# A change to a kernel

A Trainium2 kernel in raw Bass. Each change is traced through the code before it is run; then its result is given, and at the end why.

## The inputs

From the reference program:

~~~python
kernel_name = 'mk_xattn_ffn_d1_seqx_r4_3b9cda'
~~~

The reference program's inputs, by name, type and shape:

~~~text
x: float32 [8, 256, 512]
ctx_2048: float32 [8, 256, 512]
mask_Bx1x2048_fk1: float32 [8, 1, 512]
L0_xattn_Wq: float32 [256, 256]
L0_xattn_bq: float32 [256]
L0_xattn_Wk: float32 [256, 256]
L0_xattn_bk: float32 [256]
L0_xattn_Wv: float32 [256, 256]
L0_xattn_bv: float32 [256]
L0_ffn_router_w: float32 [8, 512]
L0_ffn_shared_gate: float32 [352, 512]
L0_ffn_shared_up: float32 [352, 512]
L0_ffn_shared_down: float32 [512, 352]
L0_ffn_w_gate: float32 [8, 352, 512]
L0_ffn_w_up: float32 [8, 352, 512]
L0_ffn_w_down: float32 [8, 512, 352]
~~~

## The kernel

This version passes the check below. Parts that the changes do not touch are left out, as marked.

~~~python
import concourse.bass as bass
from concourse import mybir
from contextlib import ExitStack
F32 = mybir.dt.float32
BF = mybir.dt.bfloat16
HF = mybir.dt.float16
U32 = mybir.dt.uint32
I32 = mybir.dt.int32
ALU = mybir.AluOpType
ACT = mybir.ActivationFunctionType
AX = mybir.AxisListType
B = 8
T = 512
NU = 16
NG = 32
NE = 8
NTILE = 39
# ... lines 18 to 26 stand in the diff
    def __init__(self):
        self.items = []
    def at(self, when, emit):
        self.items.append((when, len(self.items), emit))
    def run(self, eng):
        for _, _, emit in sorted(self.items, key=lambda x: x[:2]):
            emit(eng)
class Chain:
    def __init__(self, sem):
        self.sem, self.n = sem, 0
    def step(self, eng, ins):
        ins.then_inc(self.sem, 1)
# ... lines 39 to 48 stand in the diff
    stack = ExitStack()
    with stack:
        def sb(name, shape, dt):
            return stack.enter_context(nc.sbuf_tensor(name, shape, dt))
        def sem(name):
            return stack.enter_context(nc.semaphore(name))
        X = sb("X", [128, 16, T], F32)
        ident = sb("ident", [128, 128], F32)
        identb = sb("identb", [128, 128], BF)
        SW = sb("SW", [128, 4384], F32)
        sgw = SW[:, 0:1440].rearrange("p (k i) -> p k i", k=4)
        suw = SW[:, 1440:2848].rearrange("p (k i) -> p k i", k=4)
        sdw = SW[:, 2848:4384].rearrange("p (k i) -> p k i", k=3)
        YB0 = sb("YB0", [128, 8, T], BF)
        BIG = sb("BIG", [128, 8, 4352], BF)
        big = BIG[:, :, :].rearrange("p e n -> p (e n)")
# ... lines 65 to 70 stand in the diff
        E = sb("E", [128, 4, 4, T], F32)
        CT = sb("CT", [128, 2, 2, T], F32)
        XN = sb("XN", [128, 2, 2, T], F32)
        WP = sb("WP", [128, 3072], F32)
        WQ = WP[:, 0:1536].rearrange("p (a b c) -> p a b c", a=3, b=2)
        PT = WP[:, 1536:2560].bitcast(HF).rearrange("p (a b c) -> p a b c", a=2, b=2)
        ML = sb("ML", [128, 2, 4, T], F32)
        MB, U, A = ML[:, 0, 0:2, :], ML[:, 0, 2:4, :], ML[:, 1, 0:2, :]
        RB, T1 = ML[:, 1, 2, :], ML[:, 1, 3, :]
        bvB = sb("bvB", [128, 256], F32)
        bqkc = sb("bqkc", [128, 4], F32)
# ... lines 82 to 90 stand in the diff
        NT = sb("NT", [8, 2, T], HF)
        SM = sb("SM", [128, 32], F32)
        RC = sb("RC", [128, 32], F32)
        ST6 = sb("ST6", [128, 4, 6], F32)
        MV = sb("MV", [128, 4, 2], F32)
        VE = sb("VE", [128, 4], F32)
        R0 = sb("R0", [128, 4], F32)
        RT = sb("RT", [128, 4], F32)
        RR = sb("RR", [128, 2, 4], F32)
        NMR = sb("NMR", [128, 2, 4], F32)
        iotai = sb("iotai", [128, NTILE], I32)
        iotaf = sb("iotaf", [128, NTILE], F32)
        rev8 = sb("rev8", [128, 8], F32)
# ... lines 104 to 106 left out
        PS = stack.enter_context(nc.psum_tensor("PS", [128, 8, T], F32))
        AVB = 7
        ef = E[:, :, :, :].rearrange("p a b c -> p (a b c)")
# ... lines 110 to 114 left out
        Y = [CT[:, :, :, :].rearrange("p a b n -> p (a b) n"), XN[:, :, :, :].rearrange("p a b n -> p (a b) n")]
# ... lines 116 to 120 left out
        at = [2944]
# ... lines 122 to 130 left out
        LG = table([T], rows=8)
# ... lines 132 to 142 left out
        rv = rev8[:, :].rearrange("p (o a) -> p o a", o=1).broadcast_to([128, 4, 8])
        cf = CT[:, :, :, :].rearrange("p a b n -> p (a b n)").bitcast(BF)
        xf = XN[:, :, :, :].rearrange("p a b n -> p (a b n)").bitcast(BF)
        XS = [cf[:, 1024 * i:1024 * i + 1024].rearrange("p (a n) -> p a n", a=2) for i in range(2)]
        XT = [cf[:, 2048 + 1024 * i:3072 + 1024 * i].rearrange("p (k n) -> p k n", k=4) for i in range(2)]
        YS = [xf[:, 1024 * i:1024 * i + 1024].rearrange("p (a n) -> p a n", a=2) for i in range(2)]
        HT = [xf[:, 2048 + 768 * i:2816 + 768 * i].rearrange("p (k n) -> p k n", k=3) for i in range(2)]
        HE = E[:, 2, 0, 0:384].bitcast(BF).rearrange("p (a n) -> p a n", a=2)
        GB = E[:, 0, 0:4, :].rearrange("p a t -> p (a t)").bitcast(BF).rearrange("p (a t) -> p a t", a=8)
        def qb(u):
            return (u % 3 - 1) % 3
        s = {n: sem(n) for n in (
# ... lines 155 to 163 stand in the diff
        s_pw = [sem(f"pw{i}") for i in range(2)]
# ... lines 165 to 170 stand in the diff
        pe, act, dve, pool, sp = (Queue() for _ in range(5))
        dch, pch = Chain(s["dch"]), Chain(s["pch"])
        ring, mring = [], []
        for g in range(NG):
            for st in range(4):
                for jj in range(2):
                    ring.append((g / 2 + (st + .5 * jj) * IT, ("x", g, st, jj)))
                    for a in range(2):
# ... lines 179 to 187 stand in the diff
        yi = {name: i for i, (_, name) in enumerate(mring)}
        when_at = {name: t for t, name in ring + mring}
        NRING, NMX = len(ring), len(mring)
        def slot(name):
            return 3 + 2 * (zi[name] % 2)
        def take_slot(e, name):
            if zi[name] >= 2:
                e.wait_ge(s["rc"], zi[name] - 1)
        def take_bank(e, name):
            if yi[name] >= 3:
                e.wait_ge(s["mc"], yi[name] - 2)
# ... lines 199 to 222 left out
            def f(e):
                if i == 0:
                    e.wait_ge(s["fz"], 1)
                e.dma_start(xs[256 * i:256 * i + 256].rearrange("(a p) t -> p a t", p=128), YB0[:, 0:2, :])\
                    .then_inc(s["fill"], 16)
# ... lines 228 to 230 left out
        def load_tm(e):
            m8 = mask.rearrange("b (c t) -> b c t", t=32)
            for b in range(B):
                e.dma_start(TM[:, b, :], m8[b:b + 1].broadcast_to([8, 16, 32])).then_inc(s["tm"], 16)
        sp.at(0.3, load_tm)
        for b in range(2, B):
            sp.at(2 * b - 6 + .02, load_x(b))
# ... lines 238 to 241 left out
        sp.at(10.02, load_shared)
        sp.at(-20, sp_setup)
        def load_expert(i):
            def emit(e):
                e.dma_start(BIG[:, i, :], we[i]).then_inc(s["we"], 16)
# ... lines 247 to 255 stand in the diff
            e.affine_select(out=identh, in_=identh, compare_op=ALU.not_equal, fill=1.0, base=0,
                            pattern=[[-1, 128]], channel_multiplier=1).then_inc(s["id"], 1)
            e.memset(ident[:, :], 0.0).then_inc(s["id"], 1)
            e.wait_ge(s["id"], 3)
            e.affine_select(out=ident[:, :], in_=ident[:, :], compare_op=ALU.not_equal, fill=1.0, base=0,
                            pattern=[[-1, 128]], channel_multiplier=1).then_inc(s["id"], 1)
            e.memset(identb[:, :], 0.0).then_inc(s["id"], 1)
            e.wait_ge(s["id"], 5)
            e.affine_select(out=identb[:, :], in_=identb[:, :], compare_op=ALU.not_equal, fill=1.0, base=0,
                            pattern=[[-1, 128]], channel_multiplier=1).then_inc(s["id"], 1)
            e.iota(iotai[:, :], [[1, NTILE]], base=0, channel_multiplier=0).then_inc(s["id"], 1)
            e.wait_ge(s["id"], 7)
            e.tensor_copy(iotaf[:, :], iotai[:, :]).then_inc(s["id"], 1)
            e.wait_ge(s["id"], 8)
            e.tensor_scalar(rev8[:, :], iotaf[:, 0:8], -1.0, 8.0, ALU.mult, ALU.add).then_inc(s["id"], 1)
# ... lines 271 to 273 left out
        def aux_store(e):
            e.wait_ge(s["ax"], 1)
            def q_row(r, p, k):
                e.dma_start(auxq[:, r, :].rearrange("b (c t) -> b c t", t=32), ZP[:, p, k, :]).then_inc(s["axw"], 16)
            def k_row(r, p):
                e.dma_start(auxk[:, r, :].rearrange("b (c t) -> b c t", t=32), ZP[:, p, 2, :]).then_inc(s["axw"], 16)
# ... lines 280 to 285 left out
            k_row(3, 0)
            k_row(4, 1)
            e.dma_start(auxk[:, 0:2, :].rearrange("b r t -> b (r t)"), ef[0:8, 0:512].bitcast(HF))\
                .then_inc(s["axw"], 16)
# ... lines 290 to 295 stand in the diff
            e.wait_ge(s["msk"], 16)
            e.tensor_scalar(Z[:, 0, :], MK[:, :], -1.0, 32000.0, ALU.add, ALU.mult)
            e.tensor_scalar(Z[:, 1, :], MK[:, :], 32000.0, None, ALU.mult)
            dch.step(e, e.tensor_scalar(Z[:, 2, :], MK[:, :], -1.0, 32000.0, ALU.add, ALU.mult))
            dch.step(e, e.tensor_copy(ZP[:, 0, :, :], Z[:, :, :]))
            e.tensor_tensor(ZP[:, 1, :, :], Z[:, :, :], ZP[:, 0, :, :], ALU.subtract).then_inc(s["ax"], 1)
        dve.at(-10.8, dve_aux)
        def norm(n, tA, tP, tB, tN):
            k = 2 if n < 8 else 4
            x0 = 2 * n if n < 8 else 4 * (n - 8)
            def stage_a(e):
# ... lines 307 to 314 left out
                for i in range(k):
                    ins = e.bn_aggr(MV[:, i, :], ST6[:, i, :])
# ... lines 317 to 334 left out
            def normalise(e):
# ... lines 336 to 340 left out
                else:
                    if n >= 10:
                        e.wait_ge(s["gu"], tuse[n - 10] + 1)
                        e.wait_ge(s["ba"], n - 9)
                        e.wait_ge(s["yb"], n - 9)
                    elif n == 8:
                        e.wait_ge(s["mp"], yi["v", 15, 1] + 1)
                        e.wait_ge(s["rp"], zi["k", 15, 1] + 1)
                    else:
                        e.wait_ge(s["rp"], zi["q", 15, 1] + 1)
                    dst = Y[n % 2]
                for i in range(k):
                    ins = e.activation(dst[:, i, :], X[:, x0 + i, :], ACT.Identity,
                                       bias=NMR[:, n % 2, i:i + 1], scale=RR[:, n % 2, i:i + 1])
                ins.then_inc(s["xn"], 1)
            dve.at(tA, stage_a)
            pool.at(tP, stage_p)
# ... lines 358 to 363 stand in the diff
                name = ("qk"[i], w, h)
                cols = slice(256 * h, 256 * h + 256)
                def mm(e):
                    take_slot(e, name)
                    if h == 0:
                        if i == 0:
                            e.wait_ge(s["xn"], b + 1)
                        else:
                            e.wait_ge(s_ct[b % 2], 16 * (b // 2 + 1))
                        if w == 0:
                            e.wait_ge(s["w1"], 16) if i else e.wait_ge(s["w"], 32)
                    for kt in range(2):
                        src = XN[:, b % 2, kt, cols] if i == 0 else CT[:, b % 2, kt, cols]
                        ins = e.matmul(PS[:, slot(name), 0:256], WQ[:, i, kt, 128 * o:128 * o + 128], src,
                                       start=(kt == 0), stop=(kt == 1))
# ... lines 379 to 456 stand in the diff
                e.wait_ge(s_pw[0], 48 * (w + 1))
# ... lines 458 to 475 stand in the diff
                name = ("v", w, j)
                st = 2 * half + j
                bank = yi[name] % 3
                def mm(e):
                    take_bank(e, name)
                    if j == 0:
                        e.wait_ge(s_ct[b % 2], 16 * (b // 2 + 1))
                        if w == 0:
                            e.wait_ge(s["w2"], 16)
                    for kt in range(2):
                        ins = e.matmul(PS[:, bank, 0:256], CT[:, b % 2, kt, 128 * st:128 * st + 128],
                                       WQ[:, 2, kt, :], start=(kt == 0), stop=(kt == 1))
                    ins.then_inc(s["mp"], 1)
# ... lines 489 to 498 left out
                def scale(e):
# ... lines 500 to 506 left out
        def load_ctx(b):
            def emit(e):
                e.wait_ge(s["mp"], yi["v", 2 * b - 3, 1] + 1)
                e.wait_ge(s["rp"], zi["k", 2 * b - 3, 1] + 1)
# ... lines 511 to 514 left out
            sp.at(when_at["v", 2 * b - 3, 1] + .4 * IT, emit)
        def scores_max(g):
            u, j0 = g // 2, 2 * (g % 2)
            for tt in range(4):
                for jj in range(2):
                    for a in range(2):
                        name = ("s", g, tt, jj, a)
# ... lines 522 to 528 stand in the diff
                        def mx(e, tt=tt, jj=jj, a=a, name=name):
                            e.wait_ge(s["mp"], yi[name] + 1)
                            c = 4 * tt + 2 * a + jj
                            e.tensor_reduce(MX[:, g % 2, c:c + 1], PS[:, yi[name] % 3, :], AX.X, ALU.max)\
                                .then_inc(s["mc"], 1)
                        pe.at(when_at[name], mm)
                        dve.at(when_at[name] + DA, mx)
            last = ("s", g, 3, 1, 1)
            def split(e):
                e.wait_ge(s["mc"], yi[last] + 1)
                if g >= 2:
                    e.wait_ge(s["rp"], zi["n", g - 2] + 1)
                top = MX[:, g % 2, :].rearrange("p (t a j) -> p t a j", t=4, a=2)
                p = NMP[:, g % 2, :, :].rearrange("p t (a q j) -> p t a q j", a=2, q=2)
                dch.step(e, e.tensor_scalar(p[:, :, :, 0, :], top, -1 / 32768, None, ALU.mult))
                e.scalar_tensor_tensor(p[:, :, :, 1, :], top, -1 / 32768, p[:, :, :, 0, :], ALU.mult, ALU.subtract)\
                    .then_inc(s["nm"], 1)
# ... lines 546 to 548 left out
            def turn(e):
                take_slot(e, name)
                e.wait_ge(s["nm"], g + 1)
                if g == 0:
                    e.wait_ge(s["id"], 2)
                for tt in range(4):
                    ins = e.transpose(turned[:, 128 * tt:128 * tt + 128], NMP[:, g % 2, tt, :], identh)
                ins.then_inc(s["rp"], 1)
            pe.at(when_at[name], turn)
            def evac(e):
                e.wait_ge(s["rp"], zi[name] + 1)
                if g >= 2:
                    e.wait_ge(s_nl[g % 2], 32 * (g // 2))
                e.activation(NT[:, g % 2, :], turned[:, 0:T], ACT.Copy).then_inc(s["rc"], 1)
# ... lines 563 to 569 stand in the diff
            sp.at(when_at[name] + .3 * IT, place)
        def attend(g):
            u, j0, b = g // 2, 2 * (g % 2), g // 4
            t0 = g / 2
            for st in range(4):
                for jj in range(2):
                    name = ("x", g, st, jj)
                    def mm(e, st=st, jj=jj, name=name):
                        if st == 0 and jj == 0:
                            e.wait_ge(s_nl[g % 2], 32 * (g // 2 + 1))
                        take_slot(e, name)
                        for a in range(2):
                            rows = slice(64 * a, 64 * a + NK)
                            ins = e.matmul(PS[:, slot(name) + a, :],
                                           QK[rows, qb(u), 1, j0 + jj, 128 * st:128 * st + 128],
                                           QK[rows, qb(u), 0, j0 + jj, :], start=True, stop=True)
                        ins.then_inc(s["rp"], 1)
                    pe.at(when_at[name], mm)
                    def ex(e, st=st, jj=jj, name=name):
# ... lines 589 to 594 left out
                        e.activation(E[:, st, 2 * jj:2 * jj + 2, :], PS[:, slot(name):slot(name) + 2, :], ACT.Exp,
                                     scale=1 / 1024).then_inc(s["rc"], 1)
                    act.at(when_at[name] + DA, ex)
                def av(e, st=st):
                    e.wait_ge(s["rc"], zi["x", g, st, 1] + 1)
# ... lines 600 to 606 left out
                    for hh in range(4):
                        ins = e.matmul(PS[32 * hh:32 * hh + 32, AVB, :],
                                       VT[:, b % 2, st, 4 * (g % 4) + hh, :], E[:, st, hh, :],
                                       start=(st == 0), stop=(st == 3))
                    ins.then_inc(s["av"], 1)
                pe.at(t0 + (st + 1.25) * IT, av)
# ... lines 613 to 641 stand in the diff
                if u:
                    e.wait_ge(s["rw"], 16 * u)
                if u == 0:
                    e.wait_ge(s["tm"], 16 * B)
                dch.step(e, e.reciprocal(RC[:, :], SM[:, :]))
                e.tensor_tensor(RC[:, :], RC[:, :], TM[:, b, :], ALU.mult).then_inc(s["rr"], 1)
            dve.at(t0 + 14.9 / 32, recip)
            def spread(e):
# ... lines 650 to 652 left out
                if u:
                    e.wait_ge(s["a"], u)
                e.dma_start(RB[:, :], recs[u].rearrange("(h o c) t -> h o (c t)", o=1, c=16)
                            .broadcast_to([8, 16, T])).then_inc(s["rb"], 16)
# ... lines 657 to 668 stand in the diff
            norm(b, 2 * b - 5 + .70, 2 * b - 5 + .75, 2 * b - 4 + .31, 2 * b - 4 + .40)
# ... lines 670 to 676 stand in the diff
            load_ctx(b)
        for g in range(NG):
            scores_max(g)
            attend(g)
        for u in range(NU):
            finish_unit(u)
        seq = [("T", 0, 0), ("T", 0, 1), ("T", 1, 0), ("G", 0, 2), ("T", 1, 1), ("G", 0, 0), ("T", 2, 0), ("R", 0),
               ("G", 1, 2), ("T", 2, 1), ("T", 3, 0), ("R", 1), ("T", 3, 1), ("G", 2, 2), ("R", 2), ("G", 3, 2), ("R", 3),
# ... lines 685 to 712 left out
        def turn_block(blk, j):
            item = ("T", blk, j)
            pair = 2 * (gi[item] % 2)
            def mm(e):
                if blk == 0 and j == 0:
                    e.wait_ge(s["mc"], NMX)
                    e.wait_ge(s["rc"], NRING)
                    e.wait_ge(s["ave"], NG)
                wait_pair(e, item)
                e.wait_ge(s["xn"], 8 + blk + 1)
                for k in (2 * j, 2 * j + 1):
                    for nt in range(4):
                        ins = e.transpose(PS[:, pair + k % 2, 128 * nt:128 * nt + 128],
                                          Y[blk % 2][:, nt, 128 * k:128 * k + 128], ident[:, :])
                ins.then_inc(s["gu"], 1)
# ... lines 728 to 734 left out
        def shared_gate_up(blk, it):
# ... lines 736 to 738 left out
            def mm(c, k):
                def f(e):
                    if c == 0 and k == 0:
                        wait_pair(e, item)
                        e.wait_ge(s["te"], 2 * (blk + 1))
                        if blk == 0:
                            e.wait_ge(s["sw"], 48)
                    wide = w + 8 if it == 2 and c == 0 else w
                    ins = e.matmul(PS[0:wide, pair + c, :], (sgw, suw)[c][:, k, 128 * it:128 * it + wide],
                                   yT[blk][:, k, :], start=(k == 0), stop=(k == 3))
                    if c == 1 and k == 3:
                        ins.then_inc(s["gu"], 1)
                return f
# ... lines 752 to 796 left out
            def mm(e):
                e.wait_ge(s["lg"], blk + 1)
                if r >= 4:
                    e.wait_ge(s["de"], r - 3)
                for nt in range(4):
                    ins = e.transpose(PS[:, bank, 8 * nt:8 * nt + 8], LG[:, 128 * nt:128 * nt + 128],
                                      ident[0:8, 0:8])
                ins.then_inc(s["dn"], 1)
# ... lines 805 to 809 left out
                e.tensor_copy(LT, PS[:, bank, 0:32].rearrange("p (a b) -> p a b", a=4)).then_inc(s["de"], 1)
                e.wait_ge(s["de"], r + 1)
                dch.step(e, e.tensor_reduce(LM, LT, AX.X, ALU.max))
                e.tensor_tensor(LE, LT, bc(LM), ALU.subtract).then_inc(s["le"], 1)
# ... lines 814 to 832 left out
        def route():
            item = ("C",)
            r = dq[item]
            bank = 4 + r % 4
# ... lines 837 to 839 left out
            def mm(e):
                e.wait_ge(s["M"], 1)
                e.wait_ge(s["tr"], 4)
                if r >= 4:
                    e.wait_ge(s["de"], r - 3)
                m = MM.rearrange("p a b -> p (a b)")
                e.matmul(PS[:, bank, 0:128], tri, m, start=True, stop=True)
                e.matmul(PS[:, bank, 128:256], ones, m, start=True, stop=True).then_inc(s["dn"], 1)
            pe.at(when(item), mm)
            def slots(e):
# ... lines 850 to 853 left out
                e.tensor_copy(TT, PS[:, bank, 128:256].rearrange("p (a b) -> p a b", a=16)).then_inc(s["de"], 1)
                e.wait_ge(s["de"], r + 1)
                def running(src, a, b, n):
                    d = 1
                    while d < n:
# ... lines 859 to 861 left out
                        src = dst
# ... lines 863 to 902 left out
        def shared_down(blk, nt):
            item = ("D", blk, nt)
            r = dq[item]
            bank = 4 + r % 4
            def mm(e):
# ... lines 908 to 917 left out
                for it in range(3):
                    h = HS2[0:96, H2[blk], n] if it == 2 else \
                        HS[:, blk, it, n] if blk < 2 else E[:, 1, 2 * (blk - 2) + it, n]
                    ins = e.matmul(PS[:, bank, :], h, sdw[0:IW[it], it, :], start=(it == 0), stop=(it == 2))
# ... lines 922 to 927 left out
                e.scalar_tensor_tensor(acc, PS[:, bank, :], 0.5, acc, ALU.mult, ALU.add).then_inc(s["de"], 1)
            dve.at(when(item) + .7 * dt_, evac)
        def add_base(blk):
            def f(e):
                e.wait_ge(s["xn"], 8 + blk + 1)
                for nt in range(4):
                    ins = e.tensor_tensor(X[:, 4 * blk + nt, :], X[:, 4 * blk + nt, :], Y[blk % 2][:, nt, :], ALU.add)
                ins.then_inc(s["ba"], 1)
            return f
        def narrow(blk):
            def f(e):
                e.wait_ge(s["xn"], 8 + blk + 1)
                if blk == 0:
                    e.wait_ge(s["fill"], 16 * NP)
                if blk == 2:
                    e.wait_ge(s["pt0"], NU)
# ... lines 944 to 951 stand in the diff
            if q[0] == "T":
                turn_block(q[1], q[2])
            elif q[0] == "G":
                shared_gate_up(q[1], q[2])
# ... lines 956 to 963 left out
        norm(10, 14.80, 14.85, 15.10, when(("T", 0, 1)) + .6 * dt_)
        t0 = when(("G", 0, 0))
        norm(11, t0 + .8 * dt_, t0 + .85 * dt_, t0 + .9 * dt_, when(("G", 1, 2)) + .56 * dt_)
        act.at(when(("T", 0, 1)) + .55 * dt_, narrow(0))
        act.at(when(("T", 1, 1)) + .55 * dt_, narrow(1))
# ... lines 969 to 971 left out
        pool.at(15.2, add_base(1))
        pool.at(t0 + .9 * dt_, add_base(2))
        pool.at(t0 + .95 * dt_, add_base(3))
        def early_expert(i):
# ... lines 976 to 981 stand in the diff
            return f
        for i in range(7):
            pool.at(15.3 if i == 0 else 16.95 + i / 1000 if i < 4 else t0 + (.86 + i / 1000) * dt_, early_expert(i))
        expert, regs = {}, []
        def load_slots(j):
            def f(e):
                if j == 0:
                    e.wait_ge(s["sc"], 16 * 32)
                    e.wait_ge(s["ba"], 3)
                    e.wait_ge(s["yb"], 3)
                    e.wait_ge(s["gu"], tuse[2] + 1)
                if j >= 2:
                    e.wait_ge(s["xt"], j - 1)
                e.dma_start(XS[j % 2], xs[256 * j:256 * j + 256].rearrange("(a p) t -> p a t", p=128))\
                    .then_inc(s_xs[j % 2], 16)
            sp.at(tb + j - 1.5, f)
        def turn_slots(j):
            bank = PS[:, 6, :].bitcast(BF)
            def mm(e):
                e.wait_ge(s_xs[j % 2], 16 * (j // 2 + 1))
                if j == 0:
                    e.wait_ge(s["de"], ndq)
                    e.wait_ge(s["id"], 6)
                else:
                    e.wait_ge(s["xte"], j)
                for k in range(4):
                    for a in range(2):
                        ins = e.transpose(bank[:, 256 * k + 128 * a:256 * k + 128 * a + 128],
                                          XS[j % 2][:, a, 128 * k:128 * k + 128], identb[:, :])
                ins.then_inc(s["xt"], 1)
# ... lines 1012 to 1018 left out
        def gate_up(j, a):
            q = 2 * j + a
            def mm(e):
# ... lines 1022 to 1035 left out
                for c in range(2):
                    for k in range(4):
                        ins = e.matmul(PS[:, 2 * a + c, 0:352], XT[j % 2][:, k, 128 * a:128 * a + 128],
# ... lines 1039 to 1060 left out
        def turn_hidden(j, a):
            q = 2 * j + a
            bank = PS[:, 7, :].bitcast(BF)[:, 0:768].rearrange("p (k a n) -> p k a n", k=3, a=2)
            def mm(e):
                if q == 0:
                    e.wait_ge(s["hp"], 1)
                    e.wait_ge(s["de"], ndq)
                else:
                    e.wait_ge(s["hte"], q)
                e.wait_ge(s["h2"], q + 1)
                for k in range(3):
                    ins = e.transpose(bank[:, k, a, :], HE[:, a, 128 * k:128 * k + 128], identb[:, :])
                ins.then_inc(s["ht"], 1)
# ... lines 1074 to 1085 left out
        def down(j, a):
            r = 2 * j + a
            def mm(e):
                e.wait_ge(s["hte"], r + 1)
                if r >= 2:
                    e.wait_ge(s["de2"], r - 1)
                for it in range(3):
                    ins = e.matmul(PS[:, 4 + a, :], HT[j % 2][:, it, 128 * a:128 * a + 128],
                                   big[:, bass.ds(expert[r] + (2816 + 512 * it), 512)],
                                   start=(it == 0), stop=(it == 2))
                ins.then_inc(s["d2"], 1)
# ... lines 1097 to 1120 left out
        te = tb + NP + 3.0
        def gather(i, c):
            n = 2 * i + c
            def f(e):
                if n == 0:
                    e.wait_ge(s_ys[0], 8 * NP)
                    e.wait_ge(s_ys[1], 8 * NP)
                    e.wait_ge(s["h"], len(hq))
                if n >= 8:
                    e.wait_ge(s["ga"], n - 7)
                e.indirect_dma_start(GB[:, n % 8, :], None, ys,
                                     bass.IndirectOffsetOnAxis(ap=SL[:, c, i:i + 1], axis=0)).then_inc(s_g[n % 8], 16)
# ... lines 1133 to 1203 left out
~~~

## The check

Each version is built for the chip and then run in the instruction-level simulator with its race detector on. The run must end, and the outputs must be finite and agree with the reference within bounds. A version can fail by a data race, a semaphore race, a deadlock, NaN or inf, wrong values, a read of memory that it has not written, or a refusal by the build. The simulator fills memory that was never written with NaN and refuses most reads of bytes that still belong to an earlier tile.

## Change 1, to the kernel above

~~~diff
--- before.py
+++ after.py
@@ -18,9 +18,9 @@
 NP = 20
 NPRE = 3
 NX = 53
-NK = 55
 QP = (0, 1, 0)
 KP = (0, 0, 1)
+NK = 55
 IT = 1 / 8
 IW = (128, 128, 96)
 class Queue:
@@ -39,10 +39,10 @@
         self.n += 1
         eng.wait_ge(self.sem, self.n)
 def xattn_moe(nc, x, ctx, mask, maskc, wqkv, bqk, bv, sg, su, sd, we, out):
-    prt = nc.dram_tensor("scr_parts", (NU, 2, 8, 48, T), HF, kind="Internal").ap()
+    prt = nc.dram_tensor("scr_parts", (NU, 2, 8, NK, T), HF, kind="Internal").ap()
     auxq = nc.dram_tensor("scr_auxq", (B, 5, T), HF, kind="Internal").ap()
     auxk = nc.dram_tensor("scr_auxk", (B, 7, T), HF, kind="Internal").ap()
-    sums = nc.dram_tensor("scr_sums", (NU, 8, T), F32, kind="Internal").ap()
+    usc = nc.dram_tensor("scr_u", (NU, 2, 128, T), F32, kind="Internal").ap()
     recs = nc.dram_tensor("scr_recs", (NU, 128, 32), F32, kind="Internal").ap()
     xs = nc.dram_tensor("scr_xs", (256 * NP, T), BF, kind="Internal").ap()
     ys = nc.dram_tensor("scr_ys", (128 * NTILE, T), BF, kind="Internal").ap()
@@ -65,6 +65,8 @@
         QK = big[:, 0:12288].bitcast(HF).rearrange("p (a b c d) -> p a b c d", a=3, b=2, c=4)
         identh = big[:, 12288:12416].bitcast(HF)
         SQ = big[:, 13312:15360].bitcast(F32).rearrange("p (a t) -> p a t", a=2)
+        SQW = big[:, 15360:17408].bitcast(F32).rearrange("p (i k c) -> p i k c", i=2, k=2)
+        OO = big[:, 17408:17664].bitcast(F32)
         late = big[:, 24576:34816].bitcast(F32)
         VT = late[:, 0:4096].rearrange("p (a b c d) -> p a b c d", a=2, b=4, c=16)
         FB = late[:, 4096:5120].rearrange("p (a t) -> p a t", a=2)
@@ -82,9 +84,10 @@
         smc = sb("smc", [128, 32], F32)
         TM = sb("TM", [128, B, 32], F32)
         zero = sb("zero", [128, 1], F32)
-        PK = sb("PK", [128, 2], F32)
-        RO = sb("RO", [128, 2], F32)
-        PW = sb("PW", [128, 3], F32)
+        few = big[:, 17664:17792].bitcast(F32)
+        SQA = few[:, 0:4].rearrange("p (a k) -> p a k", a=2)
+        NQK, BB, PW, IQ, KN = few[:, 4:8], few[:, 8:12], few[:, 12:16], few[:, 16:18], few[:, 18:20]
+        COL = few[:, 20:36].rearrange("p (a k) -> p a k", a=2)
         mhalf = sb("mhalf", [128, 4], F32)
         MX = sb("MX", [128, 2, 16], F32)
         NMP = sb("NMP", [128, 2, 4, 8], HF)
@@ -155,9 +158,9 @@
             "we", "fill", "fz", "tr", "M", "rt", "sc", "yb", "xt", "xte", "g2", "th2", "h2", "d2", "de2", "ga", "hp", "ht", "hte",
             "w1", "w2", "tm", "fr0", "fr1", "pt0", "pt1",
             "w", "sw", "msk", "ax", "axw", "id", "vt1", "cst", "nm", "av",
-            "rp", "rc", "mp", "mc", "pk", "ro",
+            "rp", "rc", "mp", "mc", "oo", "sw2", "sqa", "bal0", "knd", "krd", "krr", "bal", "axp0",
             "ave", "vs", "sr", "rr", "rw", "rb", "a", "lnA", "lnP", "lnB", "xn",
-            "dch", "pch", "gu", "te", "th", "h", "lg", "dn", "de", "ba", "y", "le", "rx", "out", "c1")}
+            "dch", "pch", "gu", "te", "th", "h", "lg", "dn", "de", "ba", "y", "le", "rx", "out")}
         s_x = [sem(f"x{i}") for i in range(B)]
         s_ct = [sem(f"ct{i}") for i in range(2)]
         s_mb = [sem(f"mb{i}") for i in range(2)]
@@ -165,6 +168,8 @@
         s_ld = [sem(f"ld{i}") for i in range(3)]
         s_nl = [sem(f"nl{i}") for i in range(2)]
         s_u = [sem(f"u{i}") for i in range(2)]
+        s_ua = [sem(f"ua{i}") for i in range(2)]
+        s_ap = [sem(f"axp{i}") for i in "eo"]
         s_ys = [sem(f"ys{i}") for i in range(2)]
         s_xs = [sem(f"xs{i}") for i in range(2)]
         s_g = [sem(f"gth{i}") for i in range(8)]
@@ -179,9 +184,12 @@
                         mring.append((g / 2 - 1 + (st + .1 + .5 * jj + .01 * a) * IT, ("s", g, st, jj, a)))
             ring.append((g / 2 - 1 + 5.75 * IT, ("n", g)))
         for w in range(NU):
-            ring += [(w - 3 + 2.75 * IT, ("q", w, 0)), (w - 3 + 3.75 * IT, ("q", w, 1)),
-                     (w - 3 + 4.75 * IT, ("k", w, 0)), (w - 3 + 6.75 * IT, ("k", w, 1))]
-            mring += [(w - 2 + .75 * IT, ("v", w, 0)), (w - 2 + 7.75 * IT, ("v", w, 1))]
+            ring += [(w - 3 + 3.75 * IT, ("q", w, 0)), (w - 3 + 4.75 * IT, ("q", w, 1)),
+                     (w - 3 + 6.75 * IT, ("k", w, 0)), (w - 3 + 7.75 * IT, ("k", w, 1))]
+            mring += [(w - 2 + .75 * IT, ("v", w, 0)), (w - 2 + 2.75 * IT, ("v", w, 1))]
+        mring.append((-3 + 3.6 * IT, ("w",)))
+        for b in range(B):
+            mring.append((2 * b - 3 + 3.7 * IT if b == 0 else 2 * b - 4 + 5.8 * IT, ("f", b)))
         ring.sort()
         mring.sort()
         zi = {name: i for i, (_, name) in enumerate(ring)}
@@ -247,9 +255,9 @@
             return emit
         def pool_setup(e):
             e.memset(mhalf[:, :], -0.5)
-            e.memset(PW[:, 0:1], -0.25)
-            e.memset(PW[:, 1:2], 0.25)
-            e.memset(PW[:, 2:3], -1.0)
+            e.memset(PW[:, 0:2], -0.25)
+            e.memset(PW[:, 2:4], 0.25)
+            e.memset(OO, 1.0).then_inc(s["oo"], 1)
             e.memset(zero[:, :], 0.0)
             e.memset(identh, 0.0).then_inc(s["id"], 1)
             e.wait_ge(s["id"], 1)
@@ -290,6 +298,19 @@
             e.dma_start(auxk[:, 5:7, :].rearrange("b r t -> b (r t)"), ef[0:8, 512:1024].bitcast(HF))\
                 .then_inc(s["axw"], 16)
         pool.at(-12.5, aux_store)
+        def aux_place(b):
+            def f(e):
+                if b < 2:
+                    e.wait_ge(s["axw"], 10 * 16)
+                for i in range(2):
+                    n = 7 if i else 5
+                    src = (auxq, auxk)[i][b].rearrange("(o r) t -> o r t", o=1).broadcast_to([8, n, T])
+                    for o in range(2):
+                        e.dma_start(prt[2 * b + o, i, :, 48:48 + n, :], src).then_inc(s_ap[b % 2] if b else s["axp0"], 16)
+            return f
+        pool.at(-12.4, aux_place(0))
+        for b in range(1, B):
+            sp.at(-1 + .1 if b == 1 else 2 * b - 4 + .1, aux_place(b))
         def dve_aux(e):
             e.memset(ef[0:8, 0:512].bitcast(HF), 32000.0)
             e.memset(ef[0:8, 512:1024].bitcast(HF), 32768.0)
@@ -358,6 +379,85 @@
             dve.at(tB, stage_b)
             act.at(tN, normalise)
         DA = .2 * IT
+        def weight_norms():
+            name = ("w",)
+            bank = yi[name] % 3
+            def squares(e):
+                e.wait_ge(s["w"], 32)
+                e.activation(SQW[:, 0, :, :], WQ[:, 0, :, :], ACT.Square)
+                e.wait_ge(s["w1"], 16)
+                e.activation(SQW[:, 1, :, :], WQ[:, 1, :, :], ACT.Square).then_inc(s["sw2"], 1)
+            act.at(-15, squares)
+            def mm(e):
+                e.wait_ge(s["sw2"], 1)
+                e.wait_ge(s["oo"], 1)
+                for i in range(2):
+                    for o in range(2):
+                        for kt in range(2):
+                            ins = e.matmul(PS[:, bank, 2 * i + o:2 * i + o + 1], SQW[:, i, kt, 128 * o:128 * o + 128],
+                                           OO[:, 0:1], start=(kt == 0), stop=(kt == 1))
+                ins.then_inc(s["mp"], 1)
+            pe.at(when_at[name], mm)
+            def fetch(e):
+                e.wait_ge(s["mp"], yi[name] + 1)
+                dch.step(e, e.tensor_copy(NQK, PS[:, bank, 0:4]))
+                e.tensor_tensor(BB, bqkc[:, :], bqkc[:, :], ALU.mult)
+                e.tensor_scalar(NQK[:, 0:2], NQK[:, 0:2], 131072.0, None, ALU.mult).then_inc(s["mc"], 1)
+            dve.at(when_at[name] + DA, fetch)
+            def base_q(e):
+                e.wait_ge(s["mc"], yi[name] + 1)
+                pch.step(e, e.tensor_scalar(BB, BB, 512.0, None, ALU.mult))
+                pch.step(e, e.tensor_tensor(IQ, NQK[:, 0:2], BB[:, 0:2], ALU.add))
+                pch.step(e, e.tensor_scalar(IQ, IQ, 1e-30, None, ALU.max))
+                pch.step(e, e.tensor_tensor(IQ, IQ, PW[:, 0:2], ALU.pow))
+                pch.step(e, e.tensor_scalar(IQ, IQ, 8.0, None, ALU.mult))
+            pool.at(when_at[name] + .3 * IT, base_q)
+        def balance(b):
+            name = ("f", b)
+            bank = yi[name] % 3
+            r8, bq, sk, bk = (COL[:, b % 2, 2 * i:2 * i + 2] for i in range(4))
+            def squares(e):
+                e.wait_ge(s_ct[b % 2], 16 * (b // 2 + 1))
+                if b >= 2:
+                    e.wait_ge(s["mp"], yi["f", b - 2] + 1)
+                for kt in range(2):
+                    ins = e.activation(SQ[:, kt, :], CT[:, b % 2, kt, :], ACT.Square,
+                                       accum_out=SQA[:, b % 2, kt:kt + 1])
+                ins.then_inc(s["sqa"], 1)
+            act.at(-14 if b == 0 else when_at[name] - 1.2 * IT, squares)
+            def mm(e):
+                take_bank(e, name)
+                e.wait_ge(s["sqa"], b + 1)
+                for kt in range(2):
+                    ins = e.matmul(PS[:, bank, 0:1], OO, SQA[:, b % 2, kt:kt + 1], start=(kt == 0), stop=(kt == 1))
+                ins.then_inc(s["mp"], 1)
+            pe.at(when_at[name], mm)
+            def fetch(e):
+                e.wait_ge(s["mp"], yi[name] + 1)
+                if b:
+                    e.wait_ge(s["krd"], b)
+                e.tensor_tensor(KN, NQK[:, 2:4], PS[:, bank, 0:1].broadcast_to([128, 2]), ALU.mult)\
+                    .then_inc(s["mc"], 1)
+            dve.at(when_at[name] + DA, fetch)
+            def ratio(e):
+                e.wait_ge(s["mc"], yi[name] + 1)
+                if b >= 2:
+                    e.wait_ge(s["rc"], zi["k", 2 * b - 3, 1] + 1)
+                pch.step(e, e.tensor_tensor(KN, KN, BB[:, 2:4], ALU.add))
+                pch.step(e, e.tensor_scalar(KN, KN, 1e-30, None, ALU.max))
+                pch.step(e, e.tensor_tensor(KN, KN, PW[:, 2:4], ALU.pow))
+                e.tensor_tensor(r8, KN, IQ, ALU.mult).then_inc(s["krd"], 1)
+            pool.at(when_at[name] + .31 * IT, ratio)
+            def invert(e):
+                e.wait_ge(s["krd"], b + 1)
+                e.reciprocal(sk, r8).then_inc(s["krr"], 1)
+            dve.at(when_at[name] + .6 * IT, invert)
+            def columns(e):
+                e.wait_ge(s["krr"], b + 1)
+                e.tensor_tensor(bq, bqkc[:, 0:2], r8, ALU.mult)
+                pch.step(e, e.tensor_scalar(sk, sk, 256.0, None, ALU.mult))
+                e.tensor_tensor(bk, bqkc[:, 2:4], sk, ALU.mult).then_inc(s["bal"], 1)
+            pool.at(when_at[name] + .32 * IT, columns)
         def project_qk(w, i):
             b, o = w // 2, w % 2
             def half(h):
@@ -379,78 +479,42 @@
                     ins.then_inc(s["rp"], 1)
                 pe.at(when_at[name], mm)
                 def evac(e):
-                    if w == 0 and i == 0 and h == 0:
-                        e.wait_ge(s["w"], 32)
-                        e.activation(bqkc[:, 0:2], bqkc[:, 0:2], ACT.Copy, scale=8.0).then_inc(s["c1"], 1)
-                        e.activation(bqkc[:, 2:4], bqkc[:, 2:4], ACT.Copy, scale=32.0).then_inc(s["c1"], 1)
-                        e.wait_ge(s["c1"], 2)
                     e.wait_ge(s["rp"], zi[name] + 1)
+                    e.wait_ge(s["bal"], b + 1)
                     if w and h == 0:
                         e.wait_ge(s["fr%d" % i], w)
                     e.activation(FB[:, i, cols], PS[:, slot(name), 0:256], ACT.Identity,
-                                 bias=bqkc[:, 2 * i + o:2 * i + o + 1], scale=32.0 if i else 8.0).then_inc(s["rc"], 1)
+                                 bias=COL[:, b % 2, 4 * i + 2 + o:4 * i + 3 + o],
+                                 scale=COL[:, b % 2, 4 * i + o:4 * i + o + 1]).then_inc(s["rc"], 1)
                 act.at(when_at[name] + DA, evac)
             half(0)
             half(1)
-        def split_unit(w):
+        def split_part(w, i):
             b = w // 2
-            key = when_at["k", w, 1]
+            name = ("qk"[i], w, 1)
+            chain = pch if w or i else dch
+            t1 = T1[:, :] if w or i else ef[:, 7168:7680]
+            fr, pt = s["fr%d" % i], s["pt%d" % i]
             z = zero[:, 0:1].broadcast_to([128, T])
-            def peak(e):
-                e.wait_ge(s["rc"], zi["k", w, 1] + 1)
+            def split(e):
+                e.wait_ge(s["rc"], zi[name] + 1)
+                e.wait_ge(s_mb[b % 2], 16 * (b // 2 + 1))
+                if w == 0:
+                    e.wait_ge(s["id"], 1)
                 if w:
-                    e.wait_ge(s["ro"], w)
-                else:
-                    e.wait_ge(s["id"], 1)
-                if w == 0:
-                    dch.step(e, e.tensor_tensor(SQ[:, :, :], FB[:, :, :], FB[:, :, :], ALU.mult))
-                    e.tensor_reduce(PK[:, :], SQ[:, :, :], AX.X, ALU.add).then_inc(s["pk"], 1)
-                    return
-                pch.step(e, e.tensor_tensor(SQ[:, :, :], FB[:, :, :], FB[:, :, :], ALU.mult))
-                n = T // 2
-                while n > 1:
-                    pch.step(e, e.tensor_tensor(SQ[:, :, 0:n], SQ[:, :, 0:n], SQ[:, :, n:2 * n], ALU.add))
-                    n //= 2
-                e.tensor_tensor(PK[:, :], SQ[:, :, 0], SQ[:, :, 1], ALU.add).then_inc(s["pk"], 1)
-            (pool if w else dve).at(key + .4 * IT, peak)
-            def balance(e):
-                e.wait_ge(s["pk"], w + 1)
-                if w:
-                    e.wait_ge(s["fr0"], w)
-                    e.wait_ge(s["fr1"], w)
-                pch.step(e, e.tensor_scalar(PK[:, :], PK[:, :], 1e-30, None, ALU.max))
-                pch.step(e, e.tensor_tensor(PK[:, :], PK[:, :], PW[:, 0:2], ALU.pow))
-                pch.step(e, e.tensor_tensor(RO[:, 0:1], PK[:, 0:1], PK[:, 1:2], ALU.mult))
-                pch.step(e, e.tensor_tensor(PK[:, 0:1], RO[:, 0:1], PW[:, 2:3], ALU.pow))
-                pch.step(e, e.tensor_tensor(PK[:, 1:2], RO[:, 0:1], PK[:, 0:1], ALU.mult))
-                pch.step(e, e.tensor_scalar(PK[:, 1:2], PK[:, 1:2], -1.0, 2.0, ALU.mult, ALU.add))
-                e.tensor_tensor(RO[:, 1:2], PK[:, 0:1], PK[:, 1:2], ALU.mult).then_inc(s["ro"], 1)
-            pool.at(key + .41 * IT, balance)
-            def split(i):
-                chain = pch if w or i else dch
-                t1 = T1[:, :] if w or i else ef[:, 7168:7680]
-                fr, pt = s["fr%d" % i], s["pt%d" % i]
-                def f(e):
-                    e.wait_ge(s["ro"], w + 1)
-                    e.wait_ge(s_mb[b % 2], 16 * (b // 2 + 1))
-                    if w:
-                        e.wait_ge(pt, w)
-                        e.wait_ge(s_pw[i], 48 * w)
-                        e.wait_ge(s["pt%d" % (1 - i)], w + i)
-                    e.tensor_tensor(t1, FB[:, i, :], RO[:, i:i + 1].broadcast_to([128, T]), ALU.mult).then_inc(fr, 1)
-                    e.wait_ge(fr, w + 1)
-                    chain.step(e, e.tensor_tensor(t1, t1, MB[:, b % 2, :], ALU.mult))
-                    chain.step(e, e.tensor_tensor(PT[:, i, 0, :], t1, z, ALU.add))
-                    e.tensor_tensor(PT[:, i, 1, :], t1, PT[:, i, 0, :], ALU.subtract).then_inc(pt, 1)
-                (pool if w or i else dve).at(key + (.42 + .01 * i) * IT, f)
-                def write(e):
-                    e.wait_ge(pt, w + 1)
-                    for m in range(3):
-                        e.dma_start(prt[w, i, :, 16 * m:16 * m + 16, :], PT[:, i, (QP, KP)[i][m], :])\
-                            .then_inc(s_pw[i], 16)
-                sp.at(key + (3.2 + 1.4 * i) * IT, write)
-            split(0)
-            split(1)
+                    e.wait_ge(pt, w)
+                    e.wait_ge(s_pw[i], 48 * w)
+                    e.wait_ge(s["pt%d" % (1 - i)], w + i)
+                e.tensor_tensor(t1, FB[:, i, :], MB[:, b % 2, :], ALU.mult).then_inc(fr, 1)
+                e.wait_ge(fr, w + 1)
+                chain.step(e, e.tensor_tensor(PT[:, i, 0, :], t1, z, ALU.add))
+                e.tensor_tensor(PT[:, i, 1, :], t1, PT[:, i, 0, :], ALU.subtract).then_inc(pt, 1)
+            (pool if w or i else dve).at(when_at[name] + .4 * IT, split)
+            def write(e):
+                e.wait_ge(pt, w + 1)
+                for m in range(3):
+                    e.dma_start(prt[w, i, :, 16 * m:16 * m + 16, :], PT[:, i, (QP, KP)[i][m], :]).then_inc(s_pw[i], 16)
+            sp.at(when_at[name] + 1.7 * IT, write)
         def load_unit(w):
             b = w // 2
             def emit(e):
@@ -458,18 +522,13 @@
                 e.wait_ge(s_pw[1], 48 * (w + 1))
                 if w >= 3:
                     e.wait_ge(s["rp"], zi["x", 2 * w - 5, 3, 1] + 1)
-                if w == 0:
-                    e.wait_ge(s["axw"], 10 * 16)
-                done = s_ld[w % 3]
+                e.wait_ge(s_ap[b % 2], 64 * ((b + 1) // 2)) if b else e.wait_ge(s["axp0"], 64)
                 for i in range(2):
-                    src = prt[w, i].rearrange("(j a) m t -> a m j t", a=2)
-                    aux = (auxq, auxk)[i][b].rearrange("r (o t) -> r o t", o=1)
-                    n = 7 if i else 5
+                    src = prt[w, i].rearrange("(j a) r t -> a r j t", a=2)
+                    n = NK if i else NX
                     for a in range(2):
-                        e.dma_start(QK[64 * a:64 * a + 48, qb(w), i, :, :], src[a]).then_inc(done, 16)
-                        e.dma_start(QK[64 * a + 48:64 * a + 48 + n, qb(w), i, :, :], aux.broadcast_to([n, 4, T]))\
-                            .then_inc(done, 16)
-            sp.at(w - 2 + 4.7 * IT, emit)
+                        e.dma_start(QK[64 * a:64 * a + n, qb(w), i, :, :], src[a, 0:n]).then_inc(s_ld[w % 3], 16)
+            sp.at(w - 2 + 2.9 * IT, emit)
         def project_v(w):
             b, half = w // 2, w % 2
             def part(j):
@@ -522,7 +581,7 @@
                         def mm(e, tt=tt, jj=jj, a=a, name=name):
                             take_bank(e, name)
                             if g % 2 == 0 and tt == jj == a == 0:
-                                e.wait_ge(s_ld[u % 3], 8 * 16 * (u // 3 + 1))
+                                e.wait_ge(s_ld[u % 3], 4 * 16 * (u // 3 + 1))
                             rows = slice(64 * a, 64 * a + NX)
                             e.matmul(PS[:, yi[name] % 3, :], QK[rows, qb(u), 0, j0 + jj, 128 * tt:128 * tt + 128],
                                      QK[rows, qb(u), 1, j0 + jj, :], start=True, stop=True).then_inc(s["mp"], 1)
@@ -563,7 +622,7 @@
             act.at(when_at[name] + DA, evac)
             def place(e):
                 e.wait_ge(s["rc"], zi[name] + 1)
-                e.wait_ge(s_ld[u % 3], 8 * 16 * (u // 3 + 1))
+                e.wait_ge(s_ld[u % 3], 4 * 16 * (u // 3 + 1))
                 for a in range(2):
                     e.dma_start(QK[64 * a + NX:64 * a + NK, qb(u), 0, j0:j0 + 2, :], NT[4 * a:4 * a + 4, g % 2, :])\
                         .then_inc(s_nl[g % 2], 16)
@@ -613,29 +672,28 @@
             def evac(e):
                 e.wait_ge(s["av"], 4 * g + 4)
                 if g >= 2:
-                    e.wait_ge(s_u[g % 2], 80 * (g // 2))
+                    e.wait_ge(s_u[g % 2], 16 * (g // 2))
                 e.activation(U[:, g % 2, :], PS[:, AVB, :], ACT.Copy).then_inc(s["ave"], 1)
             act.at(t0 + 4.6 * IT, evac)
             def move(e):
                 e.wait_ge(s["ave"], g + 1)
-                if g % 2 == 0 and u >= 2:
-                    e.wait_ge(s["a"], u - 1)
-                if u == 0 and g == 0:
-                    e.wait_ge(s["ax"], 1)
-                for hh in range(4):
-                    m = 64 * (g % 2) + 16 * hh
-                    e.dma_start(A[m:m + 16, u % 2, :], U[32 * hh:32 * hh + 16, g % 2, :]).then_inc(s_u[g % 2], 16)
-                e.dma_start(sums[u, 2 * j0:2 * j0 + 4], U[16:128:32, g % 2, :]).then_inc(s_u[g % 2], 16)
+                e.dma_start(usc[u, g % 2], U[:, g % 2, :]).then_inc(s_u[g % 2], 16)
             sp.at(t0 + 5.2 * IT, move)
         def finish_unit(u):
             b, o = u // 2, u % 2
             t0 = u + 1 + 6 / 32
             def read(e):
-                e.wait_ge(s_u[0], 80 * (u + 1))
-                e.wait_ge(s_u[1], 80 * (u + 1))
+                e.wait_ge(s_u[0], 16 * (u + 1))
+                e.wait_ge(s_u[1], 16 * (u + 1))
                 if u:
                     e.wait_ge(s["rr"], u)
-                e.dma_start(SM[:, :], sums[u].rearrange("h (c t) -> (h c) t", t=32)).then_inc(s["sr"], 16)
+                src = usc[u].rearrange("g (h d) t -> (g h) d t", d=32)
+                e.dma_start(SM[:, :], src[:, 16, :].rearrange("h (c t) -> h c t", t=32)).then_inc(s["sr"], 16)
+                if u == 0:
+                    e.wait_ge(s["ax"], 1)
+                if u >= 2:
+                    e.wait_ge(s["a"], u - 1)
+                e.dma_start(A[:, u % 2, :], src[:, 0:16, :]).then_inc(s_ua[u % 2], 16)
             sp.at(t0 + 5 / 32, read)
             def recip(e):
                 e.wait_ge(s["sr"], 16 * (u + 1))
@@ -657,12 +715,14 @@
             sp.at(t0 + 17.5 / 32, spread)
             def add(e):
                 e.wait_ge(s["rb"], 16 * (u + 1))
-                e.wait_ge(s_u[0], 80 * (u + 1))
-                e.wait_ge(s_u[1], 80 * (u + 1))
+                e.wait_ge(s_ua[u % 2], 16 * (u // 2 + 1))
                 e.wait_ge(s["xn"], b + 1)
                 pch.step(e, e.tensor_tensor(RB[:, :], A[:, u % 2, :], RB[:, :], ALU.mult))
                 e.tensor_tensor(X[:, u, :], X[:, u, :], RB[:, :], ALU.add).then_inc(s["a"], 1)
             pool.at(t0 + 24 / 32, add)
+        weight_norms()
+        for b in range(B):
+            balance(b)
         norm(0, -12, -13, -11, -11)
         norm(1, -1.5, -1.45, -1.4, -1.35)
         for b in range(2, B):
@@ -670,7 +730,8 @@
         for w in range(NU):
             project_qk(w, 0)
             project_qk(w, 1)
-            split_unit(w)
+            split_part(w, 0)
+            split_part(w, 1)
             project_v(w)
             load_unit(w)
         for b in range(2, B):
@@ -944,8 +1005,8 @@
                     e.wait_ge(s["pt1"], NU)
                 if blk == 3:
                     e.wait_ge(s["ave"], NG)
-                    e.wait_ge(s_u[0], 80 * NU)
-                    e.wait_ge(s_u[1], 80 * NU)
+                    e.wait_ge(s_u[0], 16 * NU)
+                    e.wait_ge(s_u[1], 16 * NU)
                 e.activation(YBF[blk], Y[blk % 2], ACT.Copy).then_inc(s["yb"], 1)
             return f
         for q in seq + last:
@@ -976,6 +1037,8 @@
             def f(e):
                 if i <= 2:
                     e.wait_ge(s["rp"], zi["x", 31 if i else 29, 3, 1] + 1)
+                if i == 3:
+                    e.wait_ge(s["rc"], zi["k", 15, 1] + 1)
                 if i >= 5:
                     e.wait_ge(s["av"], 4 * NG)
                 load_expert(i)(e)
~~~

### Trace

1. Hunks in order.
- `NK` moves; it is used as the row count of `prt` (48 to 55 rows). `sums` becomes `usc` (NU,2,128,T).
- New `big` aliases: `SQW` 15360:17408, `OO` 17408:17664, `few` 17664:17792 (`SQA`, `NQK`, `BB`, `PW`, `IQ`, `KN`, `COL`). `PK` and `RO` go.
- Semaphores: `pk`, `ro`, `c1` go; `oo`, `sw2`, `sqa`, `krd`, `krr`, `bal`, `axp0`, `s_ua`, `s_ap` come, with two unused names.
- Rings: q/k/v times move; `("w",)` and `("f",b)` join `mring`.
- `pool_setup` fills the new `PW` and `OO`; `aux_place` writes the aux rows into `prt`.
- `weight_norms` and `balance` are new; `evac` uses `COL`; `split_unit` becomes `split_part`.
- `load_unit` uses 4 DMAs, and `s_ld` thresholds become 4*16.
- `move`, `read` and `add` go through `usc`. `narrow(3)` has new counts. `early_expert(3)` gains a wait.

2. Aliases. `few` holds 64 fp32 and indices reach 36. `OO` holds 128 fp32, `SQW` 1024 = 2·2·256. Printed neighbours are clear: `SQ` ends at 15360 and `late` starts at 24576. Expert 3 covers 13056..17408 and expert 4 covers 17408..21760. Does expert 4's load overwrite `COL` or `OO` while live, having no wait of its own? Pool issues it (t0+.864·dt_) after expert 3 (16.953), where Pool waited on `rc` for `k,15,1`, the last `COL` read. That evacuation needed `bal` 8, hence `krr`, `krd`, the f7 matmul and `sqa`, so `OO`, `SQA` and `SQ` are finished too.

3. `mring` start: w at -2.55 (yi 0), f0 at -2.5375 (1), v00 at -1.906 (2), v01 at -1.656 (3), f1 at -1.275 (4), then scores from -.9875. The w matmul skips `take_bank`, which is legal at yi 0. v01 reuses bank 0 and waits `mc` 1, raised after `fetch` copied the bank. f1 waits `mc` 2, raised by f0's fetch. The four w column groups open one after another, so a later `start` that clears the bank's written bits interrupts no open sum, consistent with the PSUM page of the Trainium skill. The `mc` increment of v is in left-out lines.

4. Weight norms. `squares` waits `w` 32 and `w1` 16, the project matmuls' own guards. The matmul waits `sw2` and `oo`. `bqkc` is covered by `w`, as the removed code treated it. DVE steps after the copy into `NQK` before scaling it. Pool waits `mc`, then steps each dependent instruction. `PW` was set before the `id` increments that Pool waited on.

5. Balance, b=0: sqa 1, f0 writes bank 1, `fetch` writes `KN`, Pool `ratio` raises `krd` 1, DVE `invert` raises `krr`, Pool `columns` raises `bal` 1. Does Pool blocking in `columns` (when+.32 IT) for `invert` (when+.6 IT) deadlock? For b=2 the window is .765 to .8. DVE has score maxima there, which need PE and a unit already loaded. `norm`'s Pool stage is at odd integer + .75 and `recip` at fraction .653, so DVE waits on no later Pool work.

6. Reuse. `fetch(b)` waits `krd` b before rewriting `KN`. `ratio(b)` waits for the evac of `k,2b-3,1`, the last reader of `COL[b%2]`. `SQA[b%2]` waits `mp` of f(b-2). `SQ` is one buffer for all b: is squares(1) ordered after squares(0)? ACT's q evac at about -2.506 waits `bal` 1, which follows `sqa` 1, and squares(1) is at -1.425. That orders it.

7. Values. `r8` = 8(Nk/Nq)^.25 and `sk` = 256/r8, so the product stays 256 as with 8·32. The bias columns are `bqkc·r8` and `bqkc·sk`; indices 4i+o and 4i+2+o match r8, bq, sk, bk. Bias squares lack a factor of 256 in the estimate. Does that break the result? No: q and k scales stay exact inverses per channel, so only fp16 headroom shifts.

8. `split_part`. w=0, i=0 on DVE uses `ef` scratch; i=1 on Pool uses `T1`. Later, i=0 waits `pt1` w and i=1 waits `pt0` w+1, so `T1` is serial. `FB` is read only in the instruction that raises `fr`; the next evac waits `fr`. `PT` reuse waits `s_pw` 48w. The peak removal takes its `ro` waits with it, but nothing printed still needs them.

9. `aux_place`: 2·2 DMAs = 64. b=1 needs s_ap[1] ≥ 64, b=2 s_ap[0] ≥ 64, b=3 s_ap[1] ≥ 128, b=7 s_ap[1] ≥ 256. Could b=3's increments meet b=1's wait? SP passes load_unit(2), at .3625, and load_unit(3), at 1.3625, before issuing aux_place(3) at 2.1. The `axw` wait dropped from `load_unit(0)` survives through Pool's wait before `axp0`.

10. `load_unit`: 55 rows for k and 53 for q; the row and head order equals the former layout. `place` still writes rows 53 and 54. Write q at w-3+.806, write k at w-2+.181 and load at w-2+.3625 are in order on SP. Load w waits on x of g=2w-5, time w-2.0625, so no cycle.

11. `usc`: one DMA of 128 rows per g; all four 32-row matmuls fill `U`. `(g h)` merges because the g stride is 4·32·T. Head 4g+hh lands at partitions 64g+16hh, as before. `SM` takes row 16. s_u reaches 16(u+1); move of g=2u+2 is at u+1.65, after read(u) at u+1.344. `A` reuse waits `a` u-1, and `add` waits s_ua 16(u//2+1). The old `ax` wait moved ahead of the first `A` write.

12. Moved v(w,1) goes from 7.75 to 2.75 IT. Its `VT` guard is not printed. For w=2b it runs at 2b-1.656, after the last AV of b-2 at about 2b-1.969, so the schedule stays consistent. `load_ctx` follows `when_at`, and PE had consumed `sqa` before the k matmul it waits on, so `squares` is done with `CT`.

13. `narrow(3)` no longer learns that `A` landed through `s_u`. Was that needed? `add` consumes `A` before the final normalisation, and `narrow` waits `xn`; the link from `a` to that norm is in left-out lines.

14. The riskiest new access is expert 4's load over `few` and `OO`, closed by `e.wait_ge(s["rc"], zi["k", 15, 1] + 1)` earlier on the same Pool queue. No fault follows from the printed lines; unseen uses of the new `big` ranges and of removed names remain the doubt. The forecast is a pass.

Verdict before the run: it passes the check (chance of passing: 78 in 100).

### Result

The version passed the check. It also gave the right result on a Trainium2 chip.

## Why change 1 passed

A near version failed with a semaphore race:

~~~text
SemaphoreRace: SP (I-742) increments semaphore 149:ua from 208 to 224 and is not ordered after Pool (I-12420)'s wait for it >= 208, which can be met by SP (I-711) (incremented it to 208) and also by this update: on hardware the wait may pass after either.
~~~

From that version to this one:

~~~diff
--- before.py
+++ after.py
@@ -159,5 +159,5 @@
             "w1", "w2", "tm", "fr0", "fr1", "pt0", "pt1",
             "w", "sw", "msk", "ax", "axw", "id", "vt1", "cst", "nm", "av",
-            "rp", "rc", "mp", "mc", "oo", "sw2", "sqa", "bal0", "knd", "krd", "krr", "bal", "axp0", "ua",
+            "rp", "rc", "mp", "mc", "oo", "sw2", "sqa", "bal0", "knd", "krd", "krr", "bal", "axp0",
             "ave", "vs", "sr", "rr", "rw", "rb", "a", "lnA", "lnP", "lnB", "xn",
             "dch", "pch", "gu", "te", "th", "h", "lg", "dn", "de", "ba", "y", "le", "rx", "out")}
@@ -169,4 +169,5 @@
         s_nl = [sem(f"nl{i}") for i in range(2)]
         s_u = [sem(f"u{i}") for i in range(2)]
+        s_ua = [sem(f"ua{i}") for i in range(2)]
         s_ap = [sem(f"axp{i}") for i in "eo"]
         s_ys = [sem(f"ys{i}") for i in range(2)]
@@ -693,5 +694,5 @@
                 if u >= 2:
                     e.wait_ge(s["a"], u - 1)
-                e.dma_start(A[:, u % 2, :], src[:, 0:16, :]).then_inc(s["ua"], 16)
+                e.dma_start(A[:, u % 2, :], src[:, 0:16, :]).then_inc(s_ua[u % 2], 16)
             sp.at(t0 + 5 / 32, read)
             def recip(e):
@@ -715,5 +716,5 @@
             def add(e):
                 e.wait_ge(s["rb"], 16 * (u + 1))
-                e.wait_ge(s["ua"], 16 * (u + 1))
+                e.wait_ge(s_ua[u % 2], 16 * (u // 2 + 1))
                 e.wait_ge(s["xn"], b + 1)
                 pch.step(e, e.tensor_tensor(RB[:, :], A[:, u % 2, :], RB[:, :], ALU.mult))
~~~

The riskiest place is the new transfer into `A`, which Pool's `add` consumes. The near version counted every unit on one semaphore: `.then_inc(s["ua"], 16)` against `e.wait_ge(s["ua"], 16 * (u + 1))`. The message's 208 is 16·13, so the waiting instruction is `add` of u=12; the update to 224 comes from `read` of u=13. That `read` waits `s["a"]` only to u-1 = 12, which proves `add` of u=11 done but not that `add` of u=12 has passed its wait, nor that the transfer of u=12 into `A` has landed. The message's rule is that another update, ordered neither after the wait nor after the increments that the wait counted, can also meet it. The Trainium skill's DMA page supports the hazard: early engine completions of a later DMA can fill the count of an earlier one on a shared semaphore.

This version uses `s_ua[u % 2]` with `e.wait_ge(s_ua[u % 2], 16 * (u // 2 + 1))`. For u=12 the wait is 112 on `s_ua[0]`. The next increment there comes from `read` of u=14, placed behind `e.wait_ge(s["a"], u - 1)` = 13, which `add` of u=12 raises. So each wait has one possible meeter. The same line protects the reuse of `A[:, u % 2, :]`.

The trace in hindsight. The forecast was right. Step 11 names the deciding lines, "`A` reuse waits `a` u-1, and `add` waits s_ua 16(u//2+1)", but uses them for the buffer only. It never asks whether the next unit's increment can meet `add`'s wait; that question was put in step 9 for `s_ap` and, in effect, in step 11 for `s_u`, and the near version shows it mattered for `ua`. Step 14 ranked the expert load as riskiest instead. Steps 3, 12 and 13 leaned on left-out lines: the `mc` increment of v, the `VT` guard, and the link from `a` to the last norm. The passing check settles those doubts for the simulator, and the chip run gave right values. The trace named no fault.

To carry over. When a change moves a double-buffered DMA to a new completion semaphore, check whether the next transfer's increment can be issued while neither the consumer's wait is known to have passed nor the increments it counts are known to have landed. If its guard only proves the transfer two back consumed, use one semaphore per buffer.
